# A change to a kernel

A Trainium2 kernel in raw Bass. Each change is traced through the code before it is run; then its result is given, and at the end why.

## The inputs

From the reference program:

~~~python
kernel_name = 'mk_gps_d2_gnn_r8_0b2cc1'
~~~

The reference program's inputs, by name, type and shape:

~~~text
x: float32 [6250, 256]
src: int32 [100000]
dst: int32 [100000]
edge_type_8: int32 [100000]
edge_weight: float32 [100000]
L0_gnn_w_in: float32 [256, 256]
L0_gnn_b_in: float32 [256]
L0_gnn_g_in: float32 [256]
L0_gnn_bt_in: float32 [256]
L0_gnn_w_l: float32 [3, 256, 256]
L0_gnn_a_s: float32 [3, 4, 64]
L0_gnn_a_d: float32 [3, 4, 64]
L0_gnn_b_l: float32 [3, 256]
L0_gnn_g_l: float32 [3, 256]
L0_gnn_bt_l: float32 [3, 256]
L0_mix_Wq: float32 [256, 256]
L0_mix_bq: float32 [256]
L0_mix_Wk: float32 [256, 256]
L0_mix_bk: float32 [256]
L0_mix_Wv: float32 [256, 256]
L0_mix_bv: float32 [256]
L0_mix_Wo: float32 [256, 256]
L0_mix_bo: float32 [256]
L0_mix_W1: float32 [256, 1024]
L0_mix_b1: float32 [1024]
L0_mix_W2: float32 [1024, 256]
L0_mix_b2: float32 [256]
L0_mix_ln1_g: float32 [256]
L0_mix_ln1_b: float32 [256]
L0_mix_ln2_g: float32 [256]
L0_mix_ln2_b: float32 [256]
L0_ffn_Wr: float32 [256, 8]
L0_ffn_br: float32 [8]
L0_ffn_W1: float32 [8, 256, 256]
L0_ffn_b1: float32 [8, 256]
L0_ffn_g1: float32 [8, 256]
L0_ffn_be1: float32 [8, 256]
L0_ffn_m1: float32 [8, 256]
L0_ffn_v1: float32 [8, 256]
L0_ffn_W2: float32 [8, 256, 256]
L0_ffn_b2: float32 [8, 256]
L0_ffn_g2: float32 [8, 256]
L0_ffn_be2: float32 [8, 256]
L0_ffn_m2: float32 [8, 256]
L0_ffn_v2: float32 [8, 256]
L0_ffn_Wo: float32 [8, 256, 256]
L0_ffn_bo: float32 [8, 256]
L1_gnn_weight: float32 [8, 8192]
L1_mix_Wqkv: float32 [768, 256]
L1_mix_ln1_g: float32 [256]
L1_mix_ln1_b: float32 [256]
L1_mix_W1: float32 [256, 256]
L1_mix_b1: float32 [256]
L1_mix_W2: float32 [256, 256]
L1_mix_b2: float32 [256]
L1_mix_ln2_g: float32 [256]
L1_mix_ln2_b: float32 [256]
L1_ffn_W_fx: float32 [256, 512]
L1_ffn_b_fx: float32 [512]
L1_ffn_W_x: float32 [256, 512]
L1_ffn_b_x: float32 [512]
L1_ffn_W_slice: float32 [64, 64]
L1_ffn_b_slice: float32 [64]
L1_ffn_W_q: float32 [64, 64]
L1_ffn_W_k: float32 [64, 64]
L1_ffn_W_v: float32 [64, 64]
L1_ffn_W_out: float32 [512, 256]
L1_ffn_b_out: float32 [256]
L1_ffn_temperature: float32 [1, 8, 1, 1]
~~~

## The kernel

This version passes the check below. Parts that the changes do not touch are left out, as marked.

~~~python
from contextlib import ExitStack
import numpy as np
import concourse.bass as bass
from concourse import mybir
F32 = mybir.dt.float32
F32R = mybir.dt.float32r
I32 = mybir.dt.int32
ALU = mybir.AluOpType
ACT = mybir.ActivationFunctionType
AX = mybir.AxisListType
P = 128
N_NODES = 6250
N_EDGES = 100000
D = 256
HALVES = D // P
N_TILES = 50
N_PAD = N_TILES * P
LAST_TILE = N_NODES // P
PAIR = 2
UNITS = N_TILES // PAIR
UNROLL = 5
ROUNDS = UNITS // UNROLL
GAT_LAYERS, GAT_HEADS, GAT_DIM = 3, 4, 64
# ... lines 24 to 29 left out
CHUNKS = -(-N_EDGES // P)
STEPS = CHUNKS + LAST_TILE
# ... lines 32 to 43 left out
        self.engine, self.sem, self.base, self.n = engine, sem, 0, 0
    def done(self, instruction):
        instruction.then_inc(self.sem, 1)
        self.n += 1
        self.engine.wait_ge(self.sem, self.base + self.n)
    def enter(self, i, per):
        self.before, self.per = self.base + self.n, per
        self.base, self.n = self.before + i * per, 0
    def leave(self, trips):
        assert self.n == self.per, (self.n, self.per)
        self.base, self.n = self.before + trips * self.per, 0
# ... lines 55 to 63 left out
    def sb(self, name, shape, dt=F32):
        return self.stack.enter_context(self.nc.sbuf_tensor(f"{self.tag}_{name}", shape, dt))
    def ps(self, name, shape, dt=F32):
        return self.stack.enter_context(self.nc.psum_tensor(f"{self.tag}_{name}", shape, dt))
    def sem(self, name):
        assert self.next <= LAST_SEM
        self.next += 1
        return self.stack.enter_context(self.nc.semaphore(f"{self.tag}_{name}", num=self.next - 1))
# ... lines 72 to 82 left out
def rows_of(vector):
    return vector.partition_broadcast(P)
def build_tables(nc, io, dram, keep, gathers):
    with ExitStack() as stack:
        sp_ = Space(nc, stack, "tab")
        sb, ps, sem = sp_.sb, sp_.ps, sp_.sem
# ... lines 89 to 99 left out
        ones = sb("ones", [1, P])
# ... lines 101 to 128 left out
        before = sb("before", [P, N_TILES])
        has = sb("has", [P, N_TILES])
        position = sb("position", [P, N_TILES])
        bank = [ps(f"bank{i}", [P, 512]) for i in range(8)]
        s_pads, s_fill, s_consts, s_iota = sem("pads"), sem("fill"), sem("consts"), sem("iota")
        s_flat, s_ends, s_path, s_bcast = sem("flat"), sem("ends"), sem("path"), sem("bcast")
        s_index, s_rows, s_dve, s_tabs, s_psum = sem("index"), gathers.start([UNROLL])[0][0], sem("dve"), sem("tabs"), sem("psum")
# ... lines 136 to 147 left out
        PER_BATCH = N_TILES // UNROLL
        n_fill = 1 + 1 + 2 * BLOCKS
        def line(ap):
# ... lines 151 to 153 left out
        with nc.Block() as block:
            @block.gpsimd
            def _(pool):
# ... lines 157 to 171 left out
                nc.gpsimd.affine_select(out=ident[:, :], in_=ident[:, :], compare_op=ALU.not_equal, fill=1.0,
                                        base=0, pattern=[[-1, P]], channel_multiplier=1).then_inc(s_consts, 1)
# ... lines 174 to 232 left out
            def _(dve):
# ... lines 234 to 259 left out
                def node_index(u):
                    tiles = slice(u * PER_BATCH, (u + 1) * PER_BATCH)
# ... lines 262 to 384 left out
REL = 8
L0_FF, L1_FF = 1024, 256
MOE_E = 8
INNER = 512
# ... lines 389 to 397 left out
class Normalise:
# ... lines 399 to 402 left out
        self.rstd = space.sb(f"{tag}_rstd", [P, UNROLL, PAIR])
# ... lines 404 to 407 left out
        self.s_centred = space.sem(f"{tag}_s_centred")
# ... lines 409 to 435 left out
    def finish(self, nc, u, n, out, shift):
        nc.vector.wait_ge(self.s_rstd, n)
        nc.vector.wait_ge(self.s_centred, n)
        for i in range(PAIR):
            last = nc.vector.scalar_tensor_tensor(out[:, i, :], out[:, i, :], self.rstd[:, u, i:i + 1], shift[:, :], ALU.mult, ALU.add)
        return last
# ... lines 442 to 446 left out
def project_pair(nc, bank, data_t, weight):
    for i in range(PAIR):
        for a in range(HALVES):
            last = nc.tensor.matmul(bank[:, i * D:(i + 1) * D], data_t[:, a, i * P:(i + 1) * P], weight[:, a, :],
                                    start=(a == 0), stop=(a == HALVES - 1))
    return last
# ... lines 453 to 464 left out
def loads_ahead(sp, part, loads, stores, body=None):
# ... lines 466 to 480 left out
class Ring:
    def __init__(self, banks, stages, ahead=()):
        self.banks, self.names, self.left, self.ahead = banks, list(stages), list(stages.values()), ahead
    def place(self, name, u):
        s, size = self.names.index(name) * UNROLL + u, len(self.banks)
        before, rounds_back = [q for q in range(s) if q % size == s % size], 0
# ... lines 487 to 489 left out
        shift = (self.names[q // UNROLL] in self.ahead) - (name in self.ahead)
# ... lines 491 to 494 left out
        bank, left, behind = self.place(name, u)
# ... lines 496 to 523 left out
class GroupNorm:
    def __init__(self, space, tag, eps):
# ... lines 526 to 528 left out
        self.rstd = space.sb(f"{tag}_rstd", [P, UNROLL, PAIR])
        self.eps = eps
        self.s_stats, self.s_mv, self.s_std, self.s_rstd, self.s_centred = (
            space.sem(f"{tag}_s_{n}") for n in ("stats", "mv", "std", "rstd", "centred"))
    def span(self, g):
        pairs = pairs_of(g)
# ... lines 535 to 545 left out
        u, n, size = self.span(g)
        nc.scalar.wait_ge(self.s_mv, n)
        nc.scalar.activation(self.std[:, u, :], self.mv[:, u, :, 1], ACT.Sqrt, bias=self.eps[:, 0:1]).then_inc(self.s_std, size)
    def invert(self, nc, g):
        u, n, size = self.span(g)
        nc.vector.wait_ge(self.s_std, n)
        nc.vector.reciprocal(self.rstd[:, u, :], self.std[:, u, :]).then_inc(self.s_rstd, size)
        nc.vector.wait_ge(self.s_rstd, n)
    def scale(self, nc, p, out, data):
        u = p % UNROLL
        for i in range(PAIR):
            last = nc.vector.tensor_scalar(out[:, i, :], data[:, i, :], self.mv[:, u, i, 0:1], self.rstd[:, u, i:i + 1], ALU.subtract, ALU.mult)
        return last
    def centre(self, nc, p, out, data, gain):
        u = p % UNROLL
        nc.vector.wait_ge(self.s_mv, p + 1)
        for i in range(PAIR):
            last = nc.vector.scalar_tensor_tensor(out[:, i, :], data[:, i, :], self.mv[:, u, i, 0:1], gain[:, :], ALU.subtract, ALU.mult)
        last.then_inc(self.s_centred, 1)
    def finish(self, nc, p, out, shift):
        u = p % UNROLL
        nc.vector.wait_ge(self.s_centred, p + 1)
# ... lines 568 to 573 stand in the diff
        sb, sem = space.sb, space.sem
        self.nc, self.io, self.layer, self.scores, self.ident = nc, io, layer, scores, keep["ident"]
        self.w = sb("w_l", [P, HALVES, D])
        self.a = sb("a", [P, 2, D])
        self.prod = sb("prod", [P, HALVES, 2, D])
        self.wa = sb("wa", [P, HALVES, 2 * GAT_HEADS])
        self.ht = sb("ht", [P, UNROLL, HALVES, PAIR * P])
        self.row = sb("row", [P, UNROLL, PAIR, GAT_ROW])
        self.score_bank = space.ps("score_bank", [P, 512])
# ... lines 583 to 588 stand in the diff
        self.ring = PairRing([space.ps(f"p_ring{i}", [P, 512]) for i in range(banks)], self.PE_BODY, {"turn": self.s_htc, "project": self.s_row})
        self.feat = pair_rows(dram["feat"][layer % 2])
    def start_sp(self, sp):
# ... lines 592 to 597 stand in the diff
        for i in range(HALVES):
            for j in range(2):
                last = nc.vector.tensor_tensor(self.prod[:, i, j, :], self.w[:, i, :], self.a[:, j, :], ALU.mult)
        last.then_inc(self.s_prod, 1)
# ... lines 602 to 609 stand in the diff
        act.wait_ge(self.s_ht, p + 1)
        self.nc.scalar.copy(self.ht[:, p % UNROLL].rearrange("p a n -> p (a n)"), self.ring.bank("turn", p)[:, :]).then_inc(self.s_htc, 1)
    def project_pe(self, pe, p):
# ... lines 613 to 619 stand in the diff
            c = 2 * GAT_HEADS * (PAIR * u + i)
            for k in range(HALVES):
                last = self.nc.tensor.matmul(self.score_bank[:, c:c + 2 * GAT_HEADS], self.ht[:, u, k, i * P:(i + 1) * P], self.wa[:, k, :],
                                             start=(k == 0), stop=(k == HALVES - 1))
        last.then_inc(self.s_mm, 1)
    def project_act(self, act, p):
# ... lines 626 to 629 left out
        self.nc.scalar.copy(self.row[:, u, :, 0:D], self.ring.bank("project", p)[:, :].rearrange("p (i d) -> p i d", i=PAIR)).then_inc(self.s_row, 1)
    def scores_dve(self, dve, g):
        pairs = pairs_of(g)
        u0, size = pairs[0] % UNROLL, len(pairs)
        dve.wait_ge(self.s_mm, pairs[-1] + 1)
        for p in pairs:
            if p >= UNROLL:
# ... lines 637 to 644 stand in the diff
        sp.dma_start(self.feat[:, pair_tiles(p), :], self.row[:, p % UNROLL, :, :]).then_inc(self.s_sent[p % UNROLL], 16)
    def all_sent(self, sp):
# ... lines 647 to 649 left out
    def scatter_pool(self, pool, g):
        pairs = pairs_of(g)
        pool.wait_ge(self.s_sc, pairs[-1] + 1)
        for p in pairs:
# ... lines 654 to 670 left out
def gnn_input(nc, io, dram, keep, gathers, scores):
# ... lines 672 to 674 left out
    DEEP = 2 * UNROLL
    with ExitStack() as stack:
        space = Space(nc, stack, "gin")
        sb, sem = space.sb, space.sem
        w = sb("w", [P, HALVES, D])
        rows = {n: sb(n, [P, D]) for n in ("b_in", "g_in", "bt_in")}
        x = sb("x", [P, UNROLL, PAIR, D])
        xn = sb("xn", [P, UNROLL, PAIR, D])
# ... lines 683 to 688 left out
        s_w, s_x, s_sent = sem("s_w"), space.sems("s_x", UNROLL), space.sems("s_sent", UNROLL)
        s_xn, s_xt, s_xtc, s_y, s_yb, s_ya, s_h = (sem(n) for n in ("s_xn", "s_xt", "s_xtc", "s_y", "s_yb", "s_ya", "s_h"))
        ring = PairRing([space.ps(f"ring{i}", [P, 512]) for i in range(3)], INPUT_BODY, {"turn0": s_xtc, "project0": s_yb})
        tiles, hidden = pair_rows(dram["x0"]), pair_rows(dram["hidden"])
        with nc.Block() as block:
# ... lines 694 to 717 left out
            def _(dve):
                def part(name, g):
# ... lines 720 to 736 left out
                    for p in pairs_of(g):
                        u, yp = p % UNROLL, y[:, p % DEEP]
# ... lines 739 to 811 left out
def rounds_between(engine, part, first, body, last):
    def run(parts, at, k):
        before = 0
        for name, ahead, groups in parts + [(None, 0, 0)]:
            pairs = [((k[0], k[1], k[2] + q), p) for q in range(before) for p in range(Messages.GROUP // 2)]
# ... lines 817 to 828 left out
        self.pairs, self.done, self.turn, self.total = pairs, 0, 0, UNROLL * self.turns.get(name, 1)
# ... lines 830 to 844 left out
class Messages:
    GROUP = 8
    SETS = 3
    BANKS = 2
    def __init__(self, nc, space, keep, gathers, table, acc, first_group, n_groups):
        sb, sem = space.sb, space.sem
# ... lines 851 to 855 left out
        self.bank = [space.ps(f"m_bank{i}", [P, 512]) for i in range(self.BANKS)]
# ... lines 857 to 870 left out
    def pool(self, pool):
        nc, G, S = self.nc, self.GROUP, self.SETS
# ... lines 873 to 906 left out
        done = self.number(at, self.GROUP, 2 * p + 2)
# ... lines 908 to 912 left out
    def pair_pe(self, pe, at, p):
        G = self.GROUP
# ... lines 915 to 926 left out
class MixSums:
# ... lines 928 to 931 left out
        sb, sem = space.sb, space.sem
        self.nc, self.keep, self.kv_sum, self.ones = nc, keep, kv_sum, ones
# ... lines 934 to 942 left out
        self.std, self.rstd = sb("std", [P, PAIR]), sb("rstd", [P, PAIR])
        self.bank = [space.ps(f"side{i}", [P, 512]) for i in range(3)]
# ... lines 945 to 947 left out
        self.tiles = pair_rows(cfg["x"])
# ... lines 949 to 957 left out
        for to, frm in self.loads:
# ... lines 959 to 961 left out
        after = self.pair_no(it, c) + 1
# ... lines 963 to 1035 left out
    def pe(self, pe, t, it, tags):
# ... lines 1037 to 1042 left out
        rows = slice(j * P, (j + 1) * P)
# ... lines 1044 to 1049 left out
        elif part in ("k", "v"):
            w, row, bank, done = ((self.wk, "bk", self.bank[1], self.s_k), (self.wv, "bv", self.bank[0], self.s_v))[part == "v"]
# ... lines 1052 to 1069 left out
class MixPairs:
# ... lines 1071 to 1081 left out
        sb, sem = space.sb, space.sem
# ... lines 1083 to 1089 left out
        self.rows = {n: sb(n, [P, D]) for n in ("ln1_g", "ln1_b", "ln2_g", "ln2_b")}
        self.one_row = {n: sb(n, [1, D]) for n in ("bo", "b2")}
        self.ones = ones
        self.kv, self.ks = sb("kv", [P, HALVES, P]), sb("ks", [P, HALVES, 4])
        self.x, self.xn, self.xo = (sb(n, [P, PAIR, D]) for n in ("x", "xn", "xo"))
# ... lines 1095 to 1102 left out
        self.rstd = [sb(f"rstd{i}", [P, PAIR]) for i in range(3)]
        self.bank = [space.ps(f"side{i}", [P, 512]) for i in range(3)]
# ... lines 1105 to 1110 left out
        self.tiles, self.out_tiles = pair_rows(cfg["x"]), pair_rows(cfg["out"])
# ... lines 1112 to 1142 left out
        with self.nc.allow_non_contiguous_dma(reason="biases by partition"):
# ... lines 1144 to 1257 left out
    def finish(self, dve, j, n, out, shift):
        dve.wait_ge(self.s_cen[j], n)
        dve.wait_ge(self.s_rstd[j], n)
        for i in range(PAIR):
            last = self.nc.vector.scalar_tensor_tensor(out[:, i, :], out[:, i, :], self.rstd[j][:, i:i + 1], shift[:, :], ALU.mult, ALU.add)
        return last
# ... lines 1264 to 1299 left out
    def pe(self, pe, t, it, tags):
        nc, s0, s1, s2, ident = self.nc, *self.bank, self.keep["ident"]
        for name in self.names(self.PE_AT, t, tags):
# ... lines 1303 to 1305 left out
            if part in ("turn", "att_turn", "y1_turn"):
                if part == "turn":
                    data, done = self.xn, self.s_xt
# ... lines 1309 to 1311 left out
                elif part == "att_turn":
                    data, done = self.y, self.s_att_t
                    pe.wait_ge(self.s_att, n)
                else:
                    data, done = self.y1, self.s_y1t
# ... lines 1317 to 1370 left out
def gat_messages(nc, io, dram, keep, gathers, layer, acc, side_of):
# ... lines 1372 to 1375 left out
    GROUP = 7
# ... lines 1377 to 1386 left out
    with ExitStack() as stack:
        space = Space(nc, stack, f"gm{layer}")
        sb, sem = space.sb, space.sem
# ... lines 1390 to 1401 left out
        ones = sb("ones", [1, P])
        bank = [space.ps(f"bank{i}", [P, 512]) for i in range(BANKS)]
# ... lines 1404 to 1461 left out
        with nc.Block() as block:
# ... lines 1463 to 1511 left out
            def _(dve):
# ... lines 1513 to 1544 left out
                tiles = {}
# ... lines 1546 to 1675 left out
            def _(pe):
                def softmax_part(name, w):
# ... lines 1678 to 1691 left out
                    elif name == "E":
                        pe.wait_ge(s_back_chain, n)
                        pe.sem_inc(s_turns, 1)
# ... lines 1695 to 1702 left out
                def sum_step(v, i):
# ... lines 1704 to 1708 left out
                    pe.wait_ge(s_scaled, n + 1)
# ... lines 1710 to 1713 left out
                pe.sem_inc(s_sum, AHEAD)
# ... lines 1715 to 1735 left out
def gat_finish(nc, io, dram, keep, gathers, layer, scores, acc, last_layer):
    H = GAT_HEADS
    DVE_BODY = [("moments", 1), ("sums", 2), ("finish", 1), ("scores", 0), ("total", 2)]
    ACT_BODY = [("root", 1), ("turn", 0), ("elu", 2), ("row", 0), ("scale", 3)]
    DEEP = 2 * UNROLL
# ... lines 1741 to 1755 stand in the diff
            return 16 * (p // DEEP + 1)
        with nc.Block() as block:
            @block.sync
            def _(sp):
                def part(name, g):
                    if name == "weights":
                        if g == 0:
                            for n, t in rows.items():
                                sp.dma_start(t[:, :], rows_of(io[f"L0_gnn_{n}"][layer])).then_inc(s_w, 16)
# ... lines 1765 to 1767 left out
                    for p in pairs_of(g):
                        if name == "feat":
                            if p >= DEEP:
                                sp.wait_ge(s_yf, p + 1 - DEEP)
                            sp.dma_start(feat[:, p % DEEP, :, :], tiles[:, pair_tiles(p), 0:D]).then_inc(s_feat[p % DEEP], 16)
                        elif name == "old":
                            if p >= DEEP:
                                sp.wait_ge(s_h, p + 1 - DEEP)
                            sp.dma_start(old[:, p % DEEP, :, :], hidden[:, pair_tiles(p), :]).then_inc(s_old[p % DEEP], 16)
                        elif name == "store":
                            sp.wait_ge(s_h, p + 1)
# ... lines 1779 to 1791 left out
            def _(dve):
                c = Count(dve, s_dve)
                c.done(nc.vector.tensor_tensor(e_self[:, :, :], scores[:, :, 0:H], scores[:, :, H:], ALU.add))
                c.done(nc.vector.scalar_tensor_tensor(e_self[:, :, :], e_self[:, :, :], 0.2, e_self[:, :, :], ALU.mult, ALU.max))
                c.done(nc.vector.tensor_tensor(of_edges[:, :, :], acc[:, :, GAT_ROW:], keep["absent"][:, :].unsqueeze(2).to_broadcast([P, N_TILES, H]),
# ... lines 1797 to 1799 left out
                nc.vector.tensor_tensor(of_self[:, :, :], e_self[:, :, :], e_top[:, :, :], ALU.subtract).then_inc(s_fall, 1)
                dve.wait_ge(s_factors, 1)
                c.done(nc.vector.tensor_tensor(den[:, :, :], acc[:, :, D:GAT_ROW], of_edges[:, :, :], ALU.mult))
                c.done(nc.vector.scalar_tensor_tensor(den[:, :, :], den[:, :, :], 1e-16, of_self[:, :, :], ALU.add, ALU.add))
# ... lines 1804 to 1810 stand in the diff
                            project.scores_dve(dve, g)
                        return
                    if name == "finish":
                        if project and g == 0:
                            project.start_dve(dve)
                        ln.invert(nc, g)
                    for p in pairs_of(g):
                        u, yp = p % UNROLL, y[:, p % DEEP]
                        if name == "sums":
                            for i in range(PAIR):
                                t = p * PAIR + i
                                last = nc.vector.tensor_tensor(yp[:, i].rearrange("p (h d) -> p h d", h=H), acc[:, t, 0:D].rearrange("p (h d) -> p h d", h=H),
                                                               of_edges[:, t, :].unsqueeze(2).to_broadcast([P, H, GAT_DIM]), ALU.mult)
                            last.then_inc(s_y, 1)
                        elif name == "total":
                            elu.total(nc, p, yp, yp).then_inc(s_elu, 1)
# ... lines 1827 to 1834 stand in the diff
                            dve.wait_ge(s_y, p + 1)
                            dve.wait_ge(s_scaled, p + 1)
                            nc.vector.tensor_tensor(yp, yp, feat[:, p % DEEP], ALU.add).then_inc(s_yf, 1)
# ... lines 1838 to 1853 stand in the diff
                            ln.centre(nc, p, yp, yp, rows["g_l"])
                flow(part, DVE_BODY)
            @block.scalar
            def _(act):
                act.wait_ge(s_fall, 1)
                nc.scalar.activation(of_edges[:, :, :], of_edges[:, :, :], ACT.Exp)
                nc.scalar.activation(of_self[:, :, :], of_self[:, :, :], ACT.Exp).then_inc(s_factors, 1)
                act.wait_ge(s_factors, 2)
                def part(name, g):
                    if name == "root":
                        ln.roots(nc, g)
                        return
                    for p in pairs_of(g):
                        if name == "scale":
                            act.wait_ge(s_feat[p % DEEP], landed(p))
                            for i in range(PAIR):
                                for k in range(H):
                                    one = feat[:, p % DEEP, i, k * GAT_DIM:(k + 1) * GAT_DIM]
# ... lines 1872 to 1878 stand in the diff
                        elif name == "row" and project:
                            project.project_act(act, p)
# ... lines 1881 to 1885 left out
            def _(pe):
# ... lines 1887 to 1889 left out
                def part(name, g):
                    for p in pairs_of(g):
                        if name == "turn":
                            pe.wait_ge(s_h, p + 1)
# ... lines 1894 to 1900 left out
def linear_attention_sums(nc, io, dram, keep, cfg, kv_sum, messages_of=None):
    with ExitStack() as stack:
        space = Space(nc, stack, cfg["tag"] + "a")
        sb, sem = space.sb, space.sem
# ... lines 1905 to 1913 left out
        bank = [space.ps(f"bank{u}", [P, 512]) for u in range(6)]
        messages = messages_of(space, groups_in(*SUMS_PARTS)) if messages_of else None
        ln = Normalise(space, "ln", keep["eps"])
        s_x = space.sems("s_x", UNROLL)
        (s_w, s_added, s_xn, s_xt, s_xtc, s_k, s_kb, s_neg, s_exp, s_phi, s_v, s_vb, s_va, s_kv, s_zero, s_turn, s_turned) = (
            sem(n) for n in ("s_w", "s_added", "s_xn", "s_xt", "s_xtc", "s_k", "s_kb", "s_neg", "s_exp", "s_phi", "s_v", "s_vb",
                             "s_va", "s_kv", "s_zero", "s_turn", "s_turned"))
        tiles = pair_rows(cfg["x"])
# ... lines 1922 to 2071 left out
def linear_attention_and_messages(nc, io, dram, keep, gathers, kv_sum, acc, first_group):
# ... lines 2073 to 2077 left out
    with ExitStack() as stack:
        space = Space(nc, stack, "mix1b")
        sb, sem = space.sb, space.sem
# ... lines 2081 to 2083 left out
        ones = sb("ones", [1, P])
        rows = {n: sb(n, [P, D]) for n in ("ln1_g", "ln1_b", "ln2_g", "ln2_b")}
# ... lines 2086 to 2088 left out
        xn = sb("xn", [P, UNROLL, PAIR, D])
# ... lines 2090 to 2109 left out
        tiles = pair_rows(cfg["x"])
# ... lines 2111 to 2128 left out
        with nc.Block() as block:
# ... lines 2130 to 2146 left out
            def _(dve):
# ... lines 2148 to 2157 left out
                def part(name, r):
# ... lines 2159 to 2207 left out
                    elif name == "tail":
# ... lines 2209 to 2222 left out
                        for u, n in slots(r):
                            dve.wait_ge(s_y2a, n)
                            to = acc[:, pair_at(r, u), :]
# ... lines 2226 to 2328 left out
class LogitProduct:
    H, G = 8, 64
    J = INNER // P
    def __init__(self, space, io, logit):
        sb, sem, J = space.sb, space.sem, self.J
# ... lines 2334 to 2341 left out
        (self.s_w, self.s_rest, self.s_clear, self.s_turn, self.s_turned, self.s_ready, self.s_mm, self.s_step) = (
            sem(f"lp_{n}") for n in ("w", "rest", "clear", "turn", "turned", "ready", "mm", "step"))
        self.weight = io["L1_ffn_W_x"].rearrange("(a p) n -> p a n", p=P)
        G = self.G
# ... lines 2346 to 2354 left out
        with self.nc.allow_non_contiguous_dma(reason="bias by partition"):
# ... lines 2356 to 2380 left out
    def scaled(self, nc, dve, bank):
        H, G = self.H, self.G
# ... lines 2383 to 2402 left out
def relation_features(nc, io, dram, keep, acc, logit):
# ... lines 2404 to 2407 left out
    with ExitStack() as stack:
        space = Space(nc, stack, "rel")
        sb, sem = space.sb, space.sem
# ... lines 2411 to 2414 left out
        bank = [space.ps(f"bank{u}", [P, 512]) for u in range(BANKS)]
        ln = Normalise(space, "ln", keep["eps"])
        s_x, s_sent = space.sems("s_x", UNROLL), space.sems("s_sent", UNROLL)
        s_w, s_free, s_xn, s_xt, s_xtc, s_mm, s_out, s_zero, s_tab = (
            sem(n) for n in ("s_w", "s_free", "s_xn", "s_xt", "s_xtc", "s_mm", "s_out", "s_zero", "s_tab"))
        product = LogitProduct(space, io, logit)
        ring = Ring([space.ps(f"ring{i}", [P, 512]) for i in range(4)], {"turn": s_xtc})
        tiles = pair_rows(dram["x2"])
        to = dram["rel_feat"].rearrange("(r t p) d -> p t r d", r=REL, p=P)
# ... lines 2424 to 2526 left out
def expert_mixture(nc, io, dram, keep):
    E = MOE_E
    EPS = 1e-3
    QUAD = 2 * PAIR
# ... lines 2531 to 2533 left out
    with ExitStack() as stack:
        space = Space(nc, stack, "moe")
        sb, sem = space.sb, space.sem
# ... lines 2537 to 2543 left out
        gain, shift = sb("gain", [P, 2, E * HALVES]), sb("shift", [P, 2, E * HALVES])
# ... lines 2545 to 2547 left out
        xn = sb("xn", [P, QUAD, D])
# ... lines 2549 to 2561 left out
        stats, mv = sb("stats", [P, QUAD, 6]), sb("mv", [P, QUAD, 2])
        std = sb("std", [P, QUAD])
        s_x, s_sent = space.sems("s_x", 2), space.sems("s_sent", 2)
        AT_ONCE = 2
        W_GROUPS = E // AT_ONCE
        SPARE = [(0, 1)] + [(j, g) for g in range(2, W_GROUPS) for j in range(3)]
# ... lines 2568 to 2575 stand in the diff
                             "s_l3", "s_acc", "s_route", "s_logit", "s_exp", "s_gate", "s_turn", "s_gate_t", "s_bias", "s_done",
                             "s_var", "s_par", "s_root", "s_scale"))
# ... lines 2578 to 2583 stand in the diff
                  for j in range(2) for i, n in enumerate(("b", "g", "be", "m", "v"))]
        def load(sp, s, rows, size=QUAD):
            sp.dma_start(x[:, s, 0:size, :], tiles[:, rows, :]).then_inc(s_x[s], 16)
# ... lines 2587 to 2606 left out
        with nc.Block() as block:
            @block.sync
            def _(sp):
                def load_weight(j, g):
                    if (j, g) in SPARE[2:]:
                        before_j, before_g = SPARE[SPARE.index((j, g)) - 2]
# ... lines 2613 to 2618 stand in the diff
                    for to, frm in loads:
                        sp.dma_start(to, frm).then_inc(s_w, 16)
# ... lines 2621 to 2626 left out
                load(sp, 1, slice(QUAD, 2 * QUAD))
# ... lines 2628 to 2645 left out
            def _(dve):
                c = Count(dve, s_dve)
                def parameters():
# ... lines 2649 to 2653 left out
                    dve.sem_inc(s_var, 1)
                    dve.wait_ge(s_root, 1)
                    c.done(nc.vector.reciprocal(gain[:, :, :], shift[:, :, :]))
                    c.done(nc.vector.tensor_tensor(gain[:, :, :], gain[:, :, :], par[:, :, 1, :], ALU.mult))
                    c.done(nc.vector.tensor_tensor(shift[:, :, :], par[:, :, 0, :], par[:, :, 3, :], ALU.subtract))
                    c.done(nc.vector.tensor_tensor(shift[:, :, :], shift[:, :, :], gain[:, :, :], ALU.mult))
                    nc.vector.tensor_tensor(shift[:, :, :], shift[:, :, :], par[:, :, 2, :], ALU.add).then_inc(s_scale, 1)
                    dve.wait_ge(s_w, 16 * len(loads))
                def cut_weights(j, g):
                    dve.wait_ge(s_high[j], g + 1)
                    low_part(w_low[j][:, experts(g), :, :], whole(j, g), w_high[j][:, experts(g), :, :]).then_inc(s_cutw[j], 1)
# ... lines 2665 to 2670 stand in the diff
                    c.done(last)
                    dve.sem_inc(s_std_in, 1)
                    for i in range(QUAD):
                        last = nc.vector.bn_aggr(mv[:, i, :], stats[:, i, :])
                    last.then_inc(s_std_in, 1)
                def front_end(n, s):
                    dve.wait_ge(s_std, n)
                    c.done(nc.vector.reciprocal(std[:, :], std[:, :]))
                    for i in range(QUAD):
                        last = nc.vector.tensor_scalar(xn[:, i, :], x[:, s, i, :], mv[:, i, 0:1], std[:, i:i + 1], ALU.subtract, ALU.mult)
                    last.then_inc(s_xn, 1)
                def cut_rows(n):
                    dve.wait_ge(s_xtc, n)
                    high_part(xt_high[:, :, :], xt[:, :, :]).then_inc(s_andx, 1)
                    dve.wait_ge(s_andx, n)
                    low_part(xt_low[:, :, :], xt[:, :, :], xt_high[:, :, :]).then_inc(s_cutx, 1)
                def cut_layer(j, m, e, size):
# ... lines 2688 to 2690 left out
                    high_part(high[:, e % 2, :, cols], whole[:, e % 2, :, cols]).then_inc((s_and1, s_and2)[j], 1)
                    dve.wait_ge((s_and1, s_and2)[j], m)
                    low_part(low[:, e % 2, :, cols], whole[:, e % 2, :, cols], high[:, e % 2, :, cols]).then_inc((s_cut1, s_cut2)[j], 1)
                def gates(n, s, size):
# ... lines 2695 to 2699 left out
                    nc.vector.tensor_tensor(rows, rows, top[:, 0:size].unsqueeze(2).to_broadcast([P, size, E]), ALU.subtract).then_inc(s_logit, 1)
# ... lines 2701 to 2704 left out
                    nc.vector.tensor_tensor(rows, rows, top[:, 0:size].unsqueeze(2).to_broadcast([P, size, E]), ALU.mult).then_inc(s_gate, 1)
# ... lines 2706 to 2714 left out
                def gather_expert(n_acc, s, e, size):
# ... lines 2716 to 2721 left out
                    if e == E - 1:
                        dve.sem_inc(s_done, 1)
                def unit(n, s, m, next_loaded, size=QUAD, cutting=False):
                    gates(n, s, size)
                    for e in range(E + 2):
# ... lines 2727 to 2743 left out
                            front_end(n + 1, 1 - s)
                        if cutting:
# ... lines 2746 to 2751 stand in the diff
                cut_weights(0, 0)
                cut_rows(1)
# ... lines 2754 to 2760 stand in the diff
                    for s in (1, 0):
                        k = 2 - s
# ... lines 2763 to 2767 left out
            def _(act):
                act.sem_inc(s_h1, 1)
                act.sem_inc(s_h2, 1)
# ... lines 2771 to 2781 left out
                def layer(j, m, e, size):
# ... lines 2783 to 2811 left out
                nc.scalar.activation(shift[:, :, :], par[:, :, 4, :], ACT.Sqrt, bias=bn_eps[:, 0:1]).then_inc(s_root, 1)
# ... lines 2813 to 2894 left out
def slice_attention(nc, io, dram, keep, logit, out):
    J = INNER // P
    with ExitStack() as stack:
        space = Space(nc, stack, "ffn")
        sb = space.sb
        slice_t = sb("slice_t", [P, N_TILES, INNER])
        sums = sb("sums", [P, HALVES, INNER])
        spread = sb("spread", [P, J, D])
# ... lines 2903 to 2907 left out
def slice_weights(nc, io, dram, keep, logit, tokens, slice_t, sums):
    H, G = 8, 64
    J = INNER // P
    U = UNROLL
    FIRST, LAST = ["norm", "turn", "logit0", "copy"], ["logit1", "sum0", "sum1"]
    BODY = [("logit1", 0), ("norm", 1), ("sum0", 0), ("turn", 1), ("logit0", 1), ("sum1", 0), ("copy", 1)]
    with ExitStack() as stack:
        space = Space(nc, stack, "slw")
        sb, sem = space.sb, space.sem
# ... lines 2917 to 2919 left out
        xn = sb("xn", [P, U, PAIR, D])
# ... lines 2921 to 2926 left out
        bank = [space.ps(f"bank{u}", [P, 512]) for u in range(6)]
        ln = Normalise(space, "ln", keep["eps"])
        s_x = space.sems("s_x", U)
        s_w, s_zero, s_ones, s_xn, s_xt, s_xtc, s_copied, s_sums = (
            sem(n) for n in ("s_w", "s_zero", "s_ones", "s_xn", "s_xt", "s_xtc", "s_copied", "s_sums"))
# ... lines 2932 to 2936 left out
        tiles = pair_rows(dram["x3"])
# ... lines 2938 to 3073 left out
def slice_tokens(nc, keep, tokens, sums, spread):
    G = DH = 64
    J = INNER // P
    with ExitStack() as stack:
        space = Space(nc, stack, "slt")
        sb, sem = space.sb, space.sem
# ... lines 3080 to 3090 left out
        bank = [space.ps(f"bank{i}", [P, 512]) for i in range(8)]
        s_last, s_dve, s_norm, s_token, s_heads, s_qkv, s_copied, s_score, s_vw, s_vwc, s_sub, s_exp, s_attn, s_turn, s_out = (
            sem(n) for n in ("s_last", "s_dve", "s_norm", "s_token", "s_heads", "s_qkv", "s_copied", "s_score", "s_vw", "s_vwc",
                             "s_sub", "s_exp", "s_attn", "s_turn", "s_out"))
        def pairs(ap):
# ... lines 3096 to 3181 left out
def slice_output(nc, io, dram, slice_t, spread, out):
    J = INNER // P
    with ExitStack() as stack:
        space = Space(nc, stack, "slo")
        sb, sem = space.sb, space.sem
# ... lines 3187 to 3189 left out
        bank = [space.ps(f"bank{u}", [P, 512]) for u in range(UNROLL)]
        s_x, s_sent = space.sems("s_x", UNROLL), space.sems("s_sent", UNROLL)
        s_w, s_free, s_lhs, s_bias, s_mm, s_done = (sem(n) for n in ("s_w", "s_free", "s_lhs", "s_bias", "s_mm", "s_done"))
        tiles = pair_rows(dram["x3"])
# ... lines 3194 to 3270 left out
        sb = Space(nc, stack, "keep").sb
# ... lines 3272 to 3281 left out
            scores, kv_sum = space.sb("scores", [P, N_TILES, 2 * GAT_HEADS]), space.sb("kv_sum", [P, HALVES, P + 1])
# ... lines 3283 to 3301 left out
        sb = Space(nc, stack, "layer1").sb
# ... lines 3303 to 3320 left out
    arrays, io = {}, {}
# ... lines 3322 to 3324 left out
        io[name] = nc.dram_tensor(f"in_{name}", a.shape, mybir.dt.from_np(a.dtype), kind="ExternalInput").ap()
# ... lines 3326 to 3329 left out
~~~

## The check

Each version is built for the chip and then run in the instruction-level simulator with its race detector on. The run must end, and the outputs must be finite and agree with the reference within bounds. A version can fail by a data race, a semaphore race, a deadlock, NaN or inf, wrong values, a read of memory that it has not written, or a refusal by the build. The simulator fills memory that was never written with NaN and refuses most reads of bytes that still belong to an earlier tile.

## Change 1, to the kernel above

~~~diff
--- before.py
+++ after.py
@@ -568,6 +568,12 @@
         for i in range(PAIR):
             last = nc.vector.scalar_tensor_tensor(out[:, i, :], out[:, i, :], self.rstd[:, u, i:i + 1], shift[:, :], ALU.mult, ALU.add)
         return last
+    def finish_onto(self, nc, p, out, data, base):
+        u = p % UNROLL
+        nc.vector.wait_ge(self.s_centred, p + 1)
+        for i in range(PAIR):
+            last = nc.vector.scalar_tensor_tensor(out[:, i, :], data[:, i, :], self.rstd[:, u, i:i + 1], base[:, i, :], ALU.mult, ALU.add)
+        return last
 class Projection:
     PE_BODY = [("turn", 0), ("project", 0)]
     def __init__(self, nc, space, io, dram, keep, gathers, layer, scores, banks):
@@ -583,6 +589,14 @@
         self.s_w, self.s_prod, self.s_wa, self.s_ht, self.s_htc, self.s_mm, self.s_row, self.s_sc = (
             sem(n) for n in ("p_w", "p_prod", "p_wa", "p_ht", "p_htc", "p_mm", "p_row", "p_sc"))
         self.s_sent = space.sems("p_sent", UNROLL)
+        if layer:
+            self.c_col = sb("c_col", [P, layer, HALVES])
+            self.b_row = sb("b_row", [1, D])
+            self.ones = sb("ones", [1, P])
+            self.shift = sb("shift", [1, D + 2 * GAT_HEADS])
+            self.sc_shift = sb("sc_shift", [P, 2 * GAT_HEADS])
+            self.s_c, self.s_col, self.s_line, self.s_shift, self.s_spread, self.s_lined = (
+                sem(f"p_{n}") for n in ("c", "col", "line", "shift", "spread", "lined"))
         self.first, self.first_pos = dram["first"], keep["first_pos"]
         self.s_scatter = gathers.start(range(UNROLL))
         gathers.count(range(UNROLL), N_TILES // UNROLL)
@@ -592,6 +606,11 @@
         sp.dma_start(self.w[:, :, :], self.io["L0_gnn_w_l"][self.layer].rearrange("(a p) n -> p a n", p=P)).then_inc(self.s_w, 16)
         for j, n in enumerate(("a_s", "a_d")):
             sp.dma_start(self.a[:, j, :], rows_of(self.io[f"L0_gnn_{n}"][self.layer].rearrange("h d -> (h d)"))).then_inc(self.s_w, 16)
+        if self.layer:
+            with self.nc.allow_non_contiguous_dma(reason="shift by partition"):
+                for i in range(self.layer):
+                    sp.dma_start(self.c_col[:, i, :], self.io["L0_gnn_bt_l"][i].rearrange("(a p) -> p a", p=P)).then_inc(self.s_c, 16)
+            sp.dma_start(self.b_row[:, :], self.io["L0_gnn_b_l"][self.layer].unsqueeze(0)).then_inc(self.s_c, 16)
     def start_dve(self, dve):
         nc = self.nc
         dve.wait_ge(self.s_w, 48)
@@ -602,8 +621,32 @@
         dve.wait_ge(self.s_prod, 1)
         nc.vector.tensor_reduce(self.wa[:, :, :].rearrange("p i s -> p (i s)"),
                                 self.prod[:, :, :, :].rearrange("p i j (h d) -> p (i j h) d", d=GAT_DIM), AX.X, ALU.add).then_inc(self.s_wa, 1)
+        if not self.layer:
+            return
+        nc.vector.memset(self.ones[:, :], 1.0)
+        dve.wait_ge(self.s_c, 16 * (self.layer + 1))
+        for i in range(1, self.layer):
+            nc.vector.tensor_tensor(self.c_col[:, 0, :], self.c_col[:, 0, :], self.c_col[:, i, :], ALU.add)
+        dve.sem_inc(self.s_col, 1)
+        dve.wait_ge(self.s_line, 1)
+        nc.vector.tensor_tensor(self.shift[:, 0:D], self.score_bank[0:1, 0:D], self.b_row[:, :], ALU.add)
+        nc.vector.tensor_copy(self.shift[:, D:], self.score_bank[0:1, D:D + 2 * GAT_HEADS]).then_inc(self.s_shift, 1)
+        dve.wait_ge(self.s_spread, 1)
+        nc.vector.tensor_copy(self.sc_shift[:, :], self.score_bank[:, 0:2 * GAT_HEADS]).then_inc(self.s_lined, 1)
+        dve.wait_ge(self.s_lined, 1)
     def start_pe(self, pe):
         pe.wait_ge(self.s_wa, 1)
+        if not self.layer:
+            return
+        mm, S = self.nc.tensor.matmul, 2 * GAT_HEADS
+        pe.wait_ge(self.s_col, 1)
+        for out, rhs in ((self.score_bank[0:1, 0:D], self.w), (self.score_bank[0:1, D:D + S], self.wa)):
+            for k in range(HALVES):
+                last = mm(out, self.c_col[:, 0, k:k + 1], rhs[:, k, :], start=(k == 0), stop=(k == HALVES - 1))
+        last.then_inc(self.s_line, 1)
+        pe.wait_ge(self.s_shift, 1)
+        mm(self.score_bank[:, 0:S], self.ones[:, :], self.shift[:, D:], start=True, stop=True).then_inc(self.s_spread, 1)
+        pe.wait_ge(self.s_lined, 1)
     def turn_pe(self, pe, p, data):
         transpose_pair(self.nc, self.ring.enter(pe, "turn", p), data, self.ident).then_inc(self.s_ht, 1)
     def turn_act(self, act, p):
@@ -613,7 +656,14 @@
         u = p % UNROLL
         bank = self.ring.enter(pe, "project", p)
         pe.wait_ge(self.s_htc, p + 1)
-        project_pair(self.nc, bank, self.ht[:, u], self.w)
+        if self.layer:
+            for i in range(PAIR):
+                out = bank[:, i * D:(i + 1) * D]
+                for k in range(HALVES):
+                    self.nc.tensor.matmul(out, self.ht[:, u, k, i * P:(i + 1) * P], self.w[:, k, :], start=(k == 0), stop=False)
+                self.nc.tensor.matmul(out, self.ones[:, :], self.shift[:, 0:D], start=False, stop=True)
+        else:
+            project_pair(self.nc, bank, self.ht[:, u], self.w)
         if p in GROUP_STARTS[1:]:
             pe.wait_ge(self.s_sc, p)
         for i in range(PAIR):
@@ -637,8 +687,16 @@
                 dve.wait_ge(self.s_sent[p % UNROLL], reuse(p))
         per = PAIR * 2 * GAT_HEADS
         sc = self.score_bank[:, u0 * per:(u0 + size) * per].rearrange("p (t s) -> p t s", s=2 * GAT_HEADS)
-        self.nc.vector.tensor_copy(self.row[:, u0:u0 + size, :, D:].rearrange("p u i h -> p (u i) h"), sc[:, :, 0:GAT_HEADS])
-        self.nc.vector.tensor_copy(self.scores[:, pairs[0] * PAIR:(pairs[-1] + 1) * PAIR, :], sc).then_inc(self.s_sc, size)
+        tiles = size * PAIR
+        row = self.row[:, u0:u0 + size, :, D:].rearrange("p u i h -> p (u i) h")
+        scores = self.scores[:, pairs[0] * PAIR:(pairs[-1] + 1) * PAIR, :]
+        if self.layer:
+            add = self.sc_shift[:, :].unsqueeze(1)
+            self.nc.vector.tensor_tensor(row, sc[:, :, 0:GAT_HEADS], add[:, :, 0:GAT_HEADS].to_broadcast([P, tiles, GAT_HEADS]), ALU.add)
+            self.nc.vector.tensor_tensor(scores, sc, add.to_broadcast([P, tiles, 2 * GAT_HEADS]), ALU.add).then_inc(self.s_sc, size)
+        else:
+            self.nc.vector.tensor_copy(row, sc[:, :, 0:GAT_HEADS])
+            self.nc.vector.tensor_copy(scores, sc).then_inc(self.s_sc, size)
     def send(self, sp, p):
         sp.wait_ge(self.s_row, p + 1)
         sp.wait_ge(self.s_sc, p + 1)
@@ -1741,15 +1799,15 @@
     with ExitStack() as stack:
         space = Space(nc, stack, f"gf{layer}")
         sb, sem = space.sb, space.sem
-        rows = {n: sb(n, [P, D]) for n in ("b_l", "g_l", "bt_l")}
+        rows = {n: sb(n, [P, D]) for n in (("g_l",) if layer else ("b_l", "g_l"))}
         feat, old, y = (sb(n, [P, DEEP, PAIR, D]) for n in ("feat", "old", "y"))
         h = sb("h", [P, UNROLL, PAIR, D])
         e_self, e_top, of_edges, of_self, den = (sb(n, [P, N_TILES, H]) for n in ("e_self", "e_top", "of_edges", "of_self", "den"))
         ln = GroupNorm(space, "ln", keep["eps"])
         elu = Elu(space, "elu")
         project = None if last_layer else Projection(nc, space, io, dram, keep, gathers, layer + 1, scores, 7)
-        s_w, s_scaled, s_y, s_yf, s_yb, s_elu, s_ya, s_h, s_dve, s_fall, s_factors = (
-            sem(n) for n in ("s_w", "s_scaled", "s_y", "s_yf", "s_yb", "s_elu", "s_ya", "s_h", "s_dve", "s_fall", "s_factors"))
+        s_w, s_scaled, s_y, s_yf, s_yb, s_elu, s_h, s_dve, s_fall, s_factors = (
+            sem(n) for n in ("s_w", "s_scaled", "s_y", "s_yf", "s_yb", "s_elu", "s_h", "s_dve", "s_fall", "s_factors"))
         s_feat, s_old, s_sent = space.sems("s_feat", DEEP), space.sems("s_old", DEEP), space.sems("s_sent", UNROLL)
         tiles, hidden = pair_rows(dram["feat"][layer % 2]), pair_rows(dram["hidden"])
         def landed(p):
@@ -1804,7 +1862,7 @@
                 c.done(nc.vector.reciprocal(den[:, :, :], den[:, :, :]))
                 nc.vector.tensor_tensor(of_self[:, :, :], of_self[:, :, :], den[:, :, :], ALU.mult).then_inc(s_factors, 1)
                 c.done(nc.vector.tensor_tensor(of_edges[:, :, :], of_edges[:, :, :], den[:, :, :], ALU.mult))
-                dve.wait_ge(s_w, 48)
+                dve.wait_ge(s_w, 16 * len(rows))
                 def part(name, g):
                     if name == "scores":
                         if project:
@@ -1827,8 +1885,6 @@
                         elif name == "moments":
                             dve.wait_ge(s_elu, p + 1)
                             ln.statistics(nc, p, yp)
-                        elif name == "finish":
-                            ln.finish(nc, p, yp, rows["bt_l"]).then_inc(s_ya, 1)
                     for p in pairs_of(g):
                         u, yp = p % UNROLL, y[:, p % DEEP]
                         if name == "sums":
@@ -1838,16 +1894,15 @@
                         elif name == "moments":
                             ln.aggregate(nc, p)
                         elif name == "finish":
-                            dve.wait_ge(s_ya, p + 1)
                             dve.wait_ge(s_old[p % DEEP], landed(p))
                             if p >= UNROLL:
                                 dve.wait_ge(s_sent[u], reuse(p))
                                 if project:
                                     dve.wait_ge(project.s_ht, p + 1 - UNROLL)
-                            nc.vector.tensor_tensor(h[:, u], old[:, p % DEEP], yp, ALU.add).then_inc(s_h, 1)
+                            ln.finish_onto(nc, p, h[:, u], yp, old[:, p % DEEP]).then_inc(s_h, 1)
                     for p in pairs_of(g):
                         yp = y[:, p % DEEP]
-                        if name == "sums":
+                        if name == "sums" and not layer:
                             dve.wait_ge(s_yf, p + 1)
                             nc.vector.tensor_tensor(yp, yp, both(rows["b_l"][:, :]), ALU.add).then_inc(s_yb, 1)
                         elif name == "moments":
@@ -1872,7 +1927,7 @@
                                     last = nc.scalar.activation(one, one, ACT.Copy, scale=of_self[:, p * PAIR + i, k:k + 1])
                             last.then_inc(s_scaled, 1)
                         elif name == "elu":
-                            act.wait_ge(s_yb, p + 1)
+                            act.wait_ge(s_yf if layer else s_yb, p + 1)
                             elu.part(nc, p, y[:, p % DEEP])
                         elif name == "turn" and project:
                             project.turn_act(act, p)
@@ -2568,8 +2623,8 @@
         s_wg = [space.sems(f"s_w{j}g", W_GROUPS) for j in range(3)]
         spare = sb("spare", [P, 2, AT_ONCE * HALVES * D])
         s_high, s_cutw = space.sems("s_high", 3), space.sems("s_cutw", 3)
-        s_and1, s_and2, s_cut1, s_cut2, s_andx, s_cutx = (
-            sem(n) for n in ("s_and1", "s_and2", "s_cut1", "s_cut2", "s_andx", "s_cutx"))
+        s_and1, s_and2, s_cut1, s_cut2, s_andx, s_cutx, s_shift = (
+            sem(n) for n in ("s_and1", "s_and2", "s_cut1", "s_cut2", "s_andx", "s_cutx", "s_shift"))
         (s_w, s_free, s_dve, s_std_in, s_std, s_xn, s_xt, s_xtc, s_l1, s_h1, s_l2, s_h2, s_l3, s_acc, s_route, s_logit, s_exp, s_gate,
          s_turn, s_gate_t, s_bias, s_done, s_var, s_par, s_root, s_scale) = (
             sem(n) for n in ("s_w", "s_free", "s_dve", "s_std_in", "s_std", "s_xn", "s_xt", "s_xtc", "s_l1", "s_h1", "s_l2", "s_h2",
@@ -2578,6 +2633,8 @@
         tiles, out_tiles = pair_rows(dram["x1"]), pair_rows(dram["x2"])
         hidden = pair_rows(dram["hidden"])
         weights = [io[f"L0_ffn_{n}"].rearrange("e (a p) n -> p e a n", p=P) for n in ("W1", "W2", "Wo")]
+        after_gat = sb("after_gat", [P, D])
+        shifts = [(xn[:, i, :], rows_of(io["L0_gnn_bt_l"][i])) for i in range(GAT_LAYERS)]
         loads = [(wr[:, :, :], io["L0_ffn_Wr"].rearrange("(a p) e -> p a e", p=P)), (br[:, :], rows_of(io["L0_ffn_br"])),
                   (bo[:, :], io["L0_ffn_bo"])]
         loads += [(par_rows[:, j, i, :], io[f"L0_ffn_{n}{j + 1}"].rearrange("e (a p) -> (e a) p", p=P))
@@ -2613,6 +2670,8 @@
                         sp.wait_ge(s_cutw[before_j], before_g + 1)
                     sp.dma_start(whole(j, g), weights[j][:, experts(g), :, :]).then_inc(s_wg[j][g], 16)
                 load(sp, 0, slice(0, QUAD))
+                for to, frm in shifts:
+                    sp.dma_start(to, frm).then_inc(s_shift, 16)
                 for j in range(3):
                     load_weight(j, 0)
                 with nc.allow_non_contiguous_dma(reason="small routing weights"):
@@ -2665,6 +2724,7 @@
                 def front_start(s, loaded):
                     dve.wait_ge(s_x[s], loaded)
                     c.done(nc.vector.tensor_tensor(x[:, s], x[:, s], h[:, s], ALU.add))
+                    c.done(nc.vector.tensor_tensor(x[:, s], x[:, s], after_gat[:, :].unsqueeze(1).to_broadcast([P, QUAD, D]), ALU.add))
                 def front_statistics(s):
                     for i in range(QUAD):
                         last = nc.vector.bn_stats(stats[:, i, :], x[:, s, i, :])
@@ -2746,6 +2806,9 @@
                             for j, g in group_due(e):
                                 cut_weights(j, g)
                 dve.sem_inc(s_acc, 1)
+                dve.wait_ge(s_shift, 16 * len(shifts))
+                c.done(nc.vector.tensor_tensor(after_gat[:, :], xn[:, 0, :], xn[:, 1, :], ALU.add))
+                c.done(nc.vector.tensor_tensor(after_gat[:, :], after_gat[:, :], xn[:, 2, :], ALU.add))
                 front_start(0, 32)
                 front_statistics(0)
                 front_end(1, 0)
@@ -2754,7 +2817,7 @@
                 parameters()
                 for j in (1, 2):
                     cut_weights(j, 0)
-                STEPS = 8
+                STEPS = 9
                 unit(1, 0, 0, 32, cutting=True)
                 with dve.Fori(0, N_U // 2 - 1) as r:
                     c.enter(r, 2 * STEPS)
~~~

### Trace

1. The hunks, in order.
   - `finish_onto` is added to GroupNorm: `out = data * rstd + base`.
   - Projection, for `layer` 1 and 2, gains `c_col`, `b_row`, `ones`, `shift`, `sc_shift` and six semaphores.
   - `start_sp` adds `layer` column loads and one row load on `s_c`.
   - `start_dve` adds a memset, a sum over `c_col`, `sem_inc(s_col)`, a PSUM read under `s_line`, and a copy under `s_spread`.
   - `start_pe` adds five matmuls into `score_bank`.
   - `project_pe` adds a K=1 matmul per half bank. `scores_dve` adds `sc_shift`.
   - `gat_finish` drops `bt_l` and `s_ya`, drops `b_l` when `layer` is nonzero, and writes `h` through `finish_onto`.
   - `expert_mixture` adds `s_shift`, `after_gat`, three loads into `xn` and one more `c.done`; `STEPS` becomes 9.

2. `finish_onto`: do `rstd` and the centred data stand ready? `ln.invert` ends with `nc.vector.wait_ge(self.s_rstd, n)`, and the new function waits `s_centred` for p + 1. The write to `h[:, u]` comes after the waits on `s_old`, `s_sent[u]` and `project.s_ht`, which stay. The removed `s_ya` only ordered the old in-place result, which is no longer written. `old` and `yp` are [P, 2, 256], as is `h[:, u]`. Both SBUF inputs start at partition 0. This closes.

3. The load counts. For `layer` 1, `s_c` gets one column DMA and one row DMA, 32; DVE waits `16 * (1 + 1)` = 32. For `layer` 2 it gets 48, and the wait is 48. In `gat_finish`, `16 * len(rows)` is 32 for layer 0 and 16 otherwise, matching the loop over `rows`. Each wait is for the full total, so partial DMA completions cannot satisfy it.

4. The start handshake, for possible deadlock. DVE increments `s_wa`, then `s_col`; PE waits for both, multiplies and increments `s_line`; DVE increments `s_shift`; PE increments `s_spread`; DVE increments `s_lined`, for which both wait. Each wait has its giver earlier in the chain. The call of `start_pe` is in left-out lines, but nothing printed makes these steps wait on later pairs.

5. Operands. The first matmul has stationary `c_col[:, 0, k:k+1]`, [128, 1], and moving `w[:, k, :]`, [128, 256], giving [1, 256]. The second gives [1, 8] at columns 256 to 263. The first group is finished when the second's start flag clears the bits of the bank, so no partial sum is lost. The spread has K = 1: `ones` [1, 128] and `shift[:, D:]` [1, 8] give [128, 8]. DVE takes one PSUM input per instruction in `start_dve` and in the new `scores_dve`. These are legal.

6. Who orders `ones` and `shift` before PE reads them? The memset of `ones` and the add into `shift[:, 0:D]` carry no increment, but the later `tensor_copy` in the same queue carries `.then_inc(self.s_shift, 1)`. The Trainium skill's PSUM page calls VectorE's queue strict FIFO and says an update attached to an engine instruction fires on its completion. PE waits `s_shift` before the spread, which closes both. `sc_shift` is covered by `s_lined`, awaited on DVE before `scores_dve` reads it.

7. `score_bank`: the DVE read at `s_line` follows PE's last write there; PE's spread waits `s_shift`; PE's first score matmul follows the wait on `s_lined`. No two engines hold the bank together.

8. What does `s_col` prove? The lines are `for i in range(1, self.layer):` with `nc.vector.tensor_tensor(self.c_col[:, 0, :], self.c_col[:, 0, :], self.c_col[:, i, :], ALU.add)`, then `dve.sem_inc(self.s_col, 1)`.
   - For `layer` = 1, `range(1, 1)` is empty. `c_col` comes only from the DMAs, and the `s_c` wait before the increment covers them.
   - For `layer` = 2, the loop runs once with i = 1 and writes `c_col[:, 0, :]`. That instruction has no `then_inc`, and no wait stands between it and the increment.
   - PE then runs `pe.wait_ge(self.s_col, 1)` and reads `c_col[:, 0, k:k + 1]` for both k.

   Could the standalone increment stand for completion of the add? The Trainium skill's PSUM page separates sequencer instructions from engine instructions: the sequencer waits only for dispatch of earlier instructions, and an increment on a trailing one is not a completion signal. Could another wait cover it? `s_wa` was raised by the earlier `tensor_reduce`, before the add. `s_shift`, which would cover it, is raised after `s_line`, which itself needs these matmuls. Printed neighbours use the form differently: `c.done(last)` waits before `dve.sem_inc(s_std_in, 1)`, and the PE increment of `s_turns` follows a wait. The add's write and the PE read are therefore unordered.

9. Is the `layer` = 2 Projection built? `Projection(..., layer + 1, ...)` is made in `gat_finish` unless `last_layer`; with `GAT_LAYERS` = 3, the finish of layer 1 makes `layer` 2. The path is reached.

10. The values otherwise. Hidden rows lack the sum of earlier `bt_l`; the projection adds that sum times `w`, plus `b_l`, and the scores add the sum times `wa`. The normalised attention weights sum to about one, so a constant row passes through. Layer 0 still adds `b_l` through `s_yb`; later layers let ACT wait for `s_yf`, raised by the add that produces `y`. The missing total is restored by `after_gat`. Other readers of hidden rows, if any, are not printed.

11. `expert_mixture`: `s_shift` gets 48 and DVE waits `16 * 3`. The two adds are each followed by `c.done`, and `xn` is rewritten only by the later `front_end` on the same engine. `front_start` gains one counted step per unit, so `STEPS` from 8 to 9 agrees with `leave`'s assertion.

12. The rest traces clean. The one fault is in `start_dve` for `layer` 2: nothing makes PE's stationary read of `c_col[:, 0, :]` wait for the DVE add. The missing edge exists on every schedule, so the race detector is expected to name it before any wrong value matters. The remaining doubt is whether the builder gives `sem_inc` on an engine a stronger meaning than the Trainium skill describes. The forecast is a data race on `c_col`.

Verdict before the run: it fails with a data race (chance of passing: 17 in 100).

### Result

The version failed with a data race.

~~~text
RaceCondition: Single-core race (core 0)
READ(gf1_c_col) without proper synchronization with prior op WRITE(gf1_c_col) which is DVE instruction #5551, but this READ is only synchronized with DVE instructions through #5549.
Prior Instruction I-39400 : DVE TensorTensor wait:S[gf1_p_c]>=48 out=[dt.float32@gf1_c_col_set:[[4, 128], [1, 2]]] in=[dt.float32@gf1_c_col_set:[[4, 128], [1, 2]], dt.float32@gf1_c_col_set+2:[[4, 128], [1, 2]]] op=AluOpType.add 
Current Instruction I-40366 :  PE Matmult wait:S[gf1_p_col]>=1 out=[dt.float32@gf1_score_bank_set:[[512, 1], [1, 256]]] in=[dt.float32@gf1_w_l_set:[[512, 128], [1, 256]], dt.float32@gf1_c_col_set:[[4, 128], [1, 1]]] start_tensor_calc=True stop_tensor_calc=False tile_size=(128, 32) tile_position=(0, 0) 
~~~

## Trying a fix

Step 8 found this fault. WRITE DVE #5551 is its `c_col` add in `gf1` after `S[gf1_p_c]>=48`; the READ by PE waits `S[gf1_p_col]>=1` and is synchronized only through #5549. A repair can put the add's own completion before `s_col` releases PE.

~~~diff
--- before.py
+++ after.py
@@ -627,5 +627,6 @@
         dve.wait_ge(self.s_c, 16 * (self.layer + 1))
         for i in range(1, self.layer):
-            nc.vector.tensor_tensor(self.c_col[:, 0, :], self.c_col[:, 0, :], self.c_col[:, i, :], ALU.add)
+            nc.vector.tensor_tensor(self.c_col[:, 0, :], self.c_col[:, 0, :], self.c_col[:, i, :], ALU.add).then_inc(self.s_col, 1)
+            dve.wait_ge(self.s_col, i)
         dve.sem_inc(self.s_col, 1)
         dve.wait_ge(self.s_line, 1)
@@ -640,5 +641,5 @@
             return
         mm, S = self.nc.tensor.matmul, 2 * GAT_HEADS
-        pe.wait_ge(self.s_col, 1)
+        pe.wait_ge(self.s_col, self.layer)
         for out, rhs in ((self.score_bank[0:1, 0:D], self.w), (self.score_bank[0:1, D:D + S], self.wa)):
             for k in range(HALVES):
~~~

Each add now raises `s_col` on completion, DVE waits for it, and the standalone increment follows. PE waits for `self.layer`: 1 for layer 1, 2 for layer 2, exactly the totals given. No semaphore or buffer is added, and no wait forms a cycle. The remaining risk is a second fault hidden behind the first, in the score offsets, the hidden-row readers or the counts of `expert_mixture`. Chance of passing: 85 in 100.

The patched version passed the check.

The run confirms that the add's completion now stands before PE's read, and that no second fault was hidden behind it under this check; the patched version was not run on a chip. The patch cures the fault. For `layer` 2 DVE now waits for its own add before it raises `s_col` again. For `layer` 1 the order is as before.

## Why change 1 failed

The rule comes from the Trainium skill's PSUM page: an increment on a trailing sequencer instruction is no completion signal, while one attached to the producing engine instruction fires on its completion. Before the change `c_col` did not exist, and `start_pe` waited only for `s_wa`, which is attached to the `tensor_reduce` itself. By that page a chip has the same gap: PE could read the unsummed column and shift the results wrongly.

The trace in hindsight. The forecast was right, and step 8 decided it; step 9, that the `layer` 2 path is reached, holds too. Step 1 undercounts: `expert_mixture` gains three `c.done` calls, two for `after_gat` and one in `front_start`, and `start_dve` reads PSUM twice under `s_line`. Neither count bears on the fault. Recounted: `s_c` totals 32 and 48, and `s_shift` in `expert_mixture` totals 48. Step 12's doubt, whether `sem_inc` means more to the builder, is settled for this checker: it does not. Step 4 rested on left-out lines for the call of `start_pe`, and step 10 left other readers of hidden rows open; the patched version keeps those parts unchanged and passes, so under this check both stand.

To carry over. When a new handshake uses a standalone `sem_inc` after an engine write, check that a wait on the completion of that write, or of a later compute instruction of the same engine, or an explicit drain of that engine, stands before it, or that the reader waits for such a completion by another semaphore. Check it for every trip count of the loop that writes, including the layer where the loop first runs.
